# A change to a kernel

A Trainium2 kernel in raw Bass. Each change is traced through the code before it is run; then its result is given, and at the end why.

## The inputs

The reference program's inputs, by name, type and shape:

~~~text
x: float32 [8, 512, 2048]
ctx_4096: float32 [8, 512, 2048]
L0_ffn_W: float32 [2048, 2048]
L0_ffn_bias: float32 [2048]
L0_ffn_A: float32 [16, 16, 2048]
L0_ffn_Bf: float32 [16, 2048, 16]
L0_ffn_coeffs: float32 [16]
L0_ffn_scales: float32 [16]
~~~

## The kernel

This version passes the check below. Parts that the changes do not touch are left out, as marked.

~~~python
from contextlib import ExitStack
import numpy as np
import concourse.bass as bass
from concourse import mybir
F32 = mybir.dt.float32
F16 = mybir.dt.float16
I32 = mybir.dt.int32
ALU = mybir.AluOpType
ACT = mybir.ActivationFunctionType
AX = mybir.AxisListType
T = 128
BATCH, L, D = 8, 512, 2048
TB = L // T
WC = 512
CH = 256
CHUNKS = D // CH
N = BATCH * CHUNKS
SUB = CH // T
XB, VB, LB = 3, 2, 5
LAG, KQ, WR = 14, 4, 3
UNFOLD_FROM = 8
PW, PREPARED = 4, 8
TOPK = int(2 * np.log(L))
KEPT2 = TOPK - 8
NEG = -3.0e38
EPS = 1e-5
ROWS = BATCH * L
TILES = ROWS // T
OT = D // T
DB = D // T
EXPERTS, RANK = 16, 16
ER = EXPERTS * RANK // T
W_SCALE = 2.0 ** 14
H_SCALE = 2.0 ** 10
LAG_SCALE = 2.0 ** 12
EXP_BITS = 0x7F800000
INV_BITS = 0x7F000000
ROOT_BITS = 0x5F3759DF
LINKS, TILE_LINKS, ROOT_LINKS = 12, 9, 14
def position_order():
    p = np.arange(T)
    return np.concatenate([p, 2 * T - 1 - p, 2 * T + p, L - 1 - p])
def lag_order():
    n = np.arange(1, T)
    return np.concatenate([[T], n, [0], 2 * T - n])
def transform_matrices():
    half = 2 * T
    at, lag = np.arange(T) + 0.5, lag_order()
# ... lines 49 to 62 left out
    lags[1][:, 0] = 0
    lags[1][0, 0] = -1
    lags[4][0, :] = 1
    lags[5][:, 0] = -np.cos(np.pi * sums_at)
    lags = lags.transpose(1, 0, 2)
    high = lags.astype(np.float16)
    low = (lags - high).astype(np.float16)
    inv = 2 * np.stack([[np.cos(np.outer(w, lag)), np.sin(np.outer(w, lag))] for w in (cyc, neg)]) / L
    inv[0, 0, 0] /= 2
    inv[0, 1, 0] = np.cos(np.pi * lag) / L
    out = np.stack([m.T / (half * LAG_SCALE) for m in fold])
    out[0][0] /= 2
    out[1][0] /= 2
    return {"fold": signed.transpose(1, 0, 2), "lags": np.stack([high, low], axis=1), "inv": inv.transpose(2, 0, 1, 3),
            "out": out.transpose(1, 0, 2), "ident": np.eye(T), "ident16": np.eye(T).astype(np.float16)}
def lags_of(weights):
    return weights.rearrange("p (h a l) -> p h a l", h=2, a=2)
def at_least(engine, sem, value):
    if isinstance(value, int) and value <= 0:
        return
    engine.wait_ge(sem, value)
def wait_apart(nc, engine, sem, value, cell):
    at_least(engine, sem, value)
    nc.vector.memset(cell, 0.0)
# ... lines 87 to 91 left out
        at = base + 4 * i
# ... lines 93 to 110 left out
        at = base + 3 * i
# ... lines 112 to 120 left out
class Shared:
    def __init__(self, nc, ctx, x, values, consts):
        sb = lambda name, shape, dt=F32: ctx.enter_context(nc.sbuf_tensor(name, shape, dt))
        sem = lambda name: ctx.enter_context(nc.semaphore(name))
        self.x, self.values, self.consts = x, values, consts
# ... lines 126 to 128 left out
        self.inv = sb("inv", [T, 2, 2, 2 * T])
# ... lines 130 to 139 left out
    def load_x(self, sp, n):
        sp.dma_start(self.xs[n % XB][:, :, :], chunk_of(self.x, n)).then_inc(self.x_in[n % XB], 16)
    def load_v(self, sp, n):
        sp.dma_start(self.vs[n % VB][:, :, :], chunk_of(self.values, n)).then_inc(self.v_in[n % VB], 16)
        sp.dma_start(self.last[n % LB][:, :], last_row_of(self.values, n).partition_broadcast(T)
                     ).then_inc(self.last_in[n % LB], 16)
    def load_fold(self, sp):
        sp.dma_start(self.fold[:], self.consts["fold"]).then_inc(self.const_in[0], 16)
    def load_matrices(self, sp):
        for name, dst in (("inv", self.inv), ("lags", self.lags), ("ident16", self.ident16), ("out", self.outm)):
            sp.dma_start(dst[:], self.consts[name]).then_inc(self.const_in[1], 16)
def columns_of(n):
    return slice((n % CHUNKS) * CH, (n % CHUNKS + 1) * CH)
def chunk_of(dram, n):
    return dram[n // CHUNKS, :, columns_of(n)].rearrange("(k p) d -> p k d", p=T)
def parts_of(dram, n):
    return dram[n // CHUNKS, :, :, columns_of(n)].rearrange("k p d -> p k d")
def last_row_of(dram, n):
    return dram[n // CHUNKS, 3 * T, columns_of(n)]
def flow(nc, shared, x, W, A, Bf, coeffs, scales, parts, hrow, bias, whi, wlo, wscale, out):
    x_rows = x.rearrange("b l d -> (b l) d")
    out_rows = out.rearrange("b l d -> (b l) d")
    stat, fold, lag_mat, inv, outm = shared.stat, shared.fold, shared.lags, shared.inv, shared.outm
# ... lines 163 to 165 left out
    with ExitStack() as ctx:
        sb = lambda name, shape, dt=F32: ctx.enter_context(nc.sbuf_tensor(name, shape, dt))
        sem = lambda name: ctx.enter_context(nc.semaphore(name))
# ... lines 169 to 176 left out
        with ExitStack() as early:
            pre = lambda name, shape, dt=F32: early.enter_context(nc.sbuf_tensor(name, shape, dt))
# ... lines 179 to 185 left out
        b_in_sb = w_sb[:, 2:4, :].rearrange("p a d -> p (a d)").rearrange("p (e i r) -> p e i r", e=EXPERTS, i=OT)
        bias_rows = sb("f_bias", [T, D])
        row_hi = sb("f_rowhi", [T, D], F16)
        row_lo = sb("f_rowlo", [T, D], F16)
        w_hi = [sb(f"f_whi{i}", [T, TB, KQ, T], F16) for i in range(WR)]
        w_lo = [sb(f"f_wlo{i}", [T, TB, KQ, T], F16) for i in range(WR)]
        h_hi = [sb(f"f_hhi{i}", [T, KQ, L], F16) for i in range(4)]
        h_lo = [sb(f"f_hlo{i}", [T, KQ, L], F16) for i in range(4)]
        y = [sb(f"f_y{i}", [T, TB, WC]) for i in range(2)]
        scale_sb = [sb(f"f_scale{i}", [T, WC]) for i in range(2)]
        f_bn = sb("f_bn", [T, 4, 6])
        f_mv = sb("f_mv", [T, 2])
        f_veps, f_root, f_sq, f_gain, f_shift = (
            sb(f"f_{name}", [T, 1]) for name in ("veps", "root", "sq", "gain", "shift"))
        rows = [sb(f"a_rows{i}", [T, D]) for i in range(2)]
        row_sums, minus_mean, squares = (sb(f"a_{name}", [T, 2 * TB]) for name in ("row_sums", "minus_mean", "squares"))
        root = sb("a_root", [T, TB])
        s_veps, s_root, s_sq, eps4, three_halves = (
            sb(f"a_s_{name}", [T, TB]) for name in ("veps", "root", "sq", "eps4", "three_halves"))
        bits4 = sb("a_s_bits4", [T, TB], I32)
# ... lines 206 to 212 left out
        prod = sb("a_prod", [T, 4, CH])
# ... lines 214 to 222 left out
        w_row = sb("a_w_row", [T, 2, SUB, L], F16)
# ... lines 224 to 230 left out
        top_a = sb("a_top_a", [T, SUB, 8])
# ... lines 232 to 235 left out
        ps = ctx.enter_context(nc.psum_tensor("a_ps", [T, 4, 2, CH], F32))
        f_ps = ctx.enter_context(nc.psum_tensor("f_ps", [T, TB, WC], F32))
        corr = ps[:, 0:2, :, :].rearrange("p g j c -> p g (j c)")
# ... lines 239 to 259 left out
        odd_joined = sem("a_odd_joined")
# ... lines 261 to 275 left out
        w_turned = sem("a_w_turned")
        w_moved = sem("a_w_moved")
        w_dma = sem("a_w_dma")
# ... lines 279 to 333 left out
        f_gain_done = sem("f_gain_done")
        f_shift_done = sem("f_shift_done")
        h_done = sem("f_h_done")
        hi_done = sem("f_hi_done")
        lo_done = sem("f_lo_done")
        product_mm = sem("f_product_mm")
        y_done = sem("f_y_done")
        scale_in = [sem(f"f_scale_in{i}") for i in range(2)]
        bias_in = sem("f_bias_in")
        bias_out = [sem(f"f_bias_out{i}") for i in range(2)]
        out_out = [sem(f"f_out_out{i}") for i in range(2)]
        block = ctx.enter_context(nc.Block())
        def stats_tile(w):
            if 1 <= w <= 4:
                return w - 1
            if w >= 5 and (w - 5) % CHUNKS < 4 and (w - 5) // CHUNKS < BATCH - 2:
                return TB * ((w - 5) // CHUNKS + 1) + (w - 5) % CHUNKS
            return None
        def closed_batch(w):
            if w == 5:
                return 1
            return (w - 13) // CHUNKS + 2 if w >= 13 and (w - 13) % CHUNKS == 0 and (w - 13) // CHUNKS < BATCH - 2 else None
        def rows_job(w):
            return sum(stats_tile(i) is not None or row_tile(i) is not None for i in range(w % 2, w + 1, 2))
        def row_tile(w):
            if w >= 9 and (w - 9) % CHUNKS < 4 and (w - 9) // CHUNKS < BATCH:
                return TB * ((w - 9) // CHUNKS) + (w - 9) % CHUNKS
            return None
        def product_window(w):
            b, i = divmod(w - LAG, CHUNKS)
            return (b, i) if 0 <= b < BATCH else None
        def folded_once(n):
            return UNFOLD_FROM <= n < LAG
        def turned_by_dma(n):
            at = product_window(n)
            return n < N and at is not None
        def halved_odd(n):
            return turned_by_dma(n)
        def odd_joins(n):
            return SUB * sum(halved_odd(i) for i in range(n))
        def dma_turns(n):
            return sum(turned_by_dma(i) for i in range(n))
        def finished_group(w):
            at = product_window(w - 1)
            return 4 * at[0] + at[1] // 2 if at and at[1] % 2 else None
        @block.sync
        def _(sp):
            def load_x(n):
                if n < N:
                    at_least(sp, q_mm, 2 * (n - XB + 1))
                    shared.load_x(sp, n)
            def load_v(n):
                if n >= N:
                    return
                at_least(sp, v_mm, 2 * (n - VB + 1))
                at_least(sp, z_added, n - LB + 1)
                shared.load_v(sp, n)
            def load_rows(w):
                m, r = stats_tile(w), row_tile(w)
                if m is None and r is None:
                    return
                at_least(sp, rows_done, sum(stats_tile(i) is not None for i in range(w - 1)))
                at_least(sp, lo_done, sum(row_tile(i) is not None for i in range(w - 1)))
                at_least(sp, pw_summed, 2 * min(w - 2, PREPARED))
                source = r if m is None else m + TB
                sp.dma_start(rows[w % 2][:, :], x_rows[source * T:(source + 1) * T, :]).then_inc(rows_in[w % 2], 16)
            def store_parts(n):
                sp.wait_ge(out_moved, n + 1)
                sp.dma_start(parts_of(parts, n), so[:, :, :]).then_inc(parts_out, 16)
            def turn_weights(n):
                at_least(sp, w0_mm, 2 * n)
                for part, written in enumerate((scaled, w_low)):
                    sp.wait_ge(written, SUB * (n + 1))
                    sp.dma_start_transpose(w_lag[:, part, :, :], w_row[:, part, :, :].rearrange("p g l -> p (g l)")
                                           ).then_inc(w_dma, 16)
            def store_x1(w, r):
                sp.wait_ge(row_added[w % 2], 16 * (r // 2 + 1))
                sp.dma_start(out_rows[r * T:(r + 1) * T, :], rows[w % 2][:, :]).then_inc(x1_out, 16)
            def store_h(r):
                sp.wait_ge(hi_done, r + 1)
                sp.dma_start(hrow[0, r * T:(r + 1) * T, :], row_hi[:, :]).then_inc(h_out, 16)
                sp.wait_ge(lo_done, r + 1)
                sp.dma_start(hrow[1, r * T:(r + 1) * T, :], row_lo[:, :]).then_inc(h_out, 16)
            def unit_read(u):
                g, q = u // 4, u % 4
                if u < 0:
                    return
                if q == 3:
                    sp.wait_ge(product_mm, TB * (g + 1))
                else:
                    sp.wait_ge(w_read, 3 * g + q + 1)
            def load_weights(u):
                if u >= 16 * BATCH:
                    return
                unit_read(u - WR)
                o, q = u % 16 // 4, u % 4
                for dst, source in ((w_hi, whi), (w_lo, wlo)):
                    sp.dma_start(dst[u % WR][:, :, :, :].rearrange("p a k o -> p (a k o)"),
                                 source[:, o, q].rearrange("p a k o -> p (a k o)")).then_inc(w_in[u % WR], 16)
            def load_h(b, q):
                if b >= BATCH:
                    return
                unit_read(16 * (b - 1) + 12 + q)
                sp.wait_ge(h_out, 32 * TB * (b + 1))
                cols = slice(q * KQ * T, (q + 1) * KQ * T)
                for dst, part in ((h_hi, 0), (h_lo, 1)):
                    sp.dma_start_transpose(dst[q][:, :, :], hrow[part, b * L:(b + 1) * L, cols]).then_inc(h_in[q], 16)
            def load_bias():
                sp.wait_ge(delta_mm, TB * OT)
                sp.dma_start(bias_rows[:, :], bias.partition_broadcast(T)).then_inc(bias_in, 16)
            def load_scale(g):
                if g >= 4 * BATCH:
                    return
                cols = slice(g % 4 * WC, (g % 4 + 1) * WC)
                at_least(sp, y_done, TB * (g - 1))
                sp.dma_start(scale_sb[g % 2][:, :], wscale[cols].partition_broadcast(T)).then_inc(scale_in[g % 2], 16)
            def load_tile(n):
                if n >= OT:
                    return
                if n < 2:
                    sp.wait_ge(x_bn_done, TB)
                elif n < PW:
                    sp.wait_ge(b_packed, 2 * ER)
                else:
                    sp.wait_ge(p_lo_done, n - PW + 1)
                sp.dma_start(w_sb[:, n % PW, :], W[n * T:(n + 1) * T, :]).then_inc(pw_in[n % PW], 16)
            def turn_high(n):
                sp.wait_ge(p_hi_done, n + 1)
                at_least(sp, p_hi_out, 16 * (n - 1))
                sp.dma_start_transpose(p_hi_t[n % 2][:, :, :], p_hi[n % 2][:, :]).then_inc(p_hi_turned, 16)
            def turn_low(n):
                sp.wait_ge(p_lo_done, n + 1)
                at_least(sp, p_lo_out, 16 * n)
                sp.dma_start_transpose(p_lo_t[:, :, :], p_lo[n % 2][:, :]).then_inc(p_lo_turned, 16)
            def tile_of(dram, n):
                return dram[:, n // TB, :, n % TB].rearrange("p q k o -> p q (k o)")
            def store_high(n):
                sp.wait_ge(p_hi_turned, 16 * (n + 1))
                sp.dma_start(tile_of(whi, n), p_hi_t[n % 2][:, :, :].rearrange("p (q k) o -> p q (k o)", k=KQ)
                             ).then_inc(p_hi_out, 16)
            def store_low(n):
                sp.wait_ge(p_lo_turned, 16 * (n + 1))
                sp.dma_start(tile_of(wlo, n), p_lo_t[:, :, :].rearrange("p (q k) o -> p q (k o)", k=KQ)
                             ).then_inc(p_lo_out, 16)
            def load_first_rows(k, dst):
                sp.dma_start(dst, x_rows[k * T:(k + 1) * T, :]).then_inc(px_in[k], 16)
# ... lines 480 to 486 left out
            shared.load_matrices(sp)
            sp.dma_start(ident, shared.consts["ident"]).then_inc(shared.ident_in, 16)
            shared.load_v(sp, 1)
            shared.load_x(sp, 1)
# ... lines 491 to 504 left out
            for w in range(windows + 1):
# ... lines 506 to 510 left out
                load_x(w + 3)
                if made:
                    turn_high(2 * w - 4)
                if at:
                    load_weights(unit + 2)
                if at and at[1] == 0 and at[0] > 0:
                    for q in range(2, 4):
                        load_h(at[0], q)
                if g is not None:
                    load_scale(g + 2)
                if row_tile(w - 1) is not None:
                    store_h(row_tile(w - 1))
                if w > PREPARED:
                    load_rows(w + 1)
                if at and at[1] == 7:
                    for q in range(2):
                        load_h(at[0] + 1, q)
                if r is not None:
                    store_x1(w, r)
                if made:
                    store_high(2 * w - 4)
                    turn_low(2 * w - 4)
                    load_tile(2 * w - 4 + PW)
                    turn_high(2 * w - 3)
                    store_low(2 * w - 4)
                if w == LAG - 1:
                    sp.wait_ge(p_hi_out, 16 * OT)
                    sp.wait_ge(p_lo_out, 16 * OT)
                    sp.wait_ge(scale_out, 16 * OT)
                    load_weights(0)
                    load_weights(1)
                    load_scale(0)
                    load_scale(1)
                if turned_by_dma(w):
                    turn_weights(w)
                if at:
                    load_weights(unit + 3)
                load_v(w + 3)
                if w == LAG - 1:
                    for q in range(4):
                        load_h(0, q)
                if w == PREPARED:
# ... lines 553 to 562 left out
                if PREPARED + 1 <= w < PREPARED + 1 + TB:
                    for n in range(TB * (w - PREPARED - 1), TB * (w - PREPARED)):
                        sp.dma_start(wscale[n * T:(n + 1) * T].unsqueeze(1), down[:, n:n + 1]).then_inc(scale_out, 16)
                if 1 <= w <= N:
                    store_parts(w - 1)
# ... lines 568 to 573 left out
        def _(pe):
            def fold_matmul(pair, j, k, source):
                return nc.tensor.matmul(ps[:, pair, j, :], fold[:, k, :], source, start=True, stop=True)
            def fold_two(pair, j, terms):
                for i, (k, source) in enumerate(terms):
                    mm = nc.tensor.matmul(ps[:, pair, j, :], fold[:, k, :], source, start=(i == 0), stop=(i == 1))
                return mm
            def values(n):
                pe.wait_ge(v_folded, n + 1)
                at_least(pe, w0_used, 2 * (n - 1))
                if folded_once(n):
                    fold_two(2, 0, ((0, tv[:, 0, :]), (0, tv[:, 1, :])))
                    fold_two(2, 1, ((2, tv[:, 2, :]), (4, tv[:, 3, :]))).then_inc(v_mm, 1)
                    fold_two(3, 0, ((1, tv[:, 2, :]), (1, tv[:, 3, :])))
                    fold_two(3, 1, ((3, tv[:, 0, :]), (5, tv[:, 1, :]))).then_inc(v_mm, 1)
                    return
                v = vs[n % VB]
                fold_matmul(2, 0, 0, v[:, 0, :])
                fold_matmul(2, 1, 2, v[:, 3, :]).then_inc(v_mm, 1)
                fold_matmul(3, 0, 1, v[:, 1, :])
                fold_matmul(3, 1, 3, v[:, 2, :]).then_inc(v_mm, 1)
            def upper(n):
                pe.wait_ge(v_moved, n + 1)
                fold_matmul(2, 0, 0, tv[:, 1, :])
                fold_matmul(2, 1, 2, tv[:, 3, :]).then_inc(u_mm, 1)
                pe.wait_ge(v_patched, n + 1)
                fold_matmul(3, 0, 1, tv[:, 3, :])
                fold_matmul(3, 1, 3, tv[:, 1, :]).then_inc(u_mm, 1)
# ... lines 602 to 630 left out
            def turn_weights(n):
                for part, written in enumerate((scaled, w_low)):
                    turned = ps[:, part, :, :].rearrange("p j c -> p (j c)").bitcast(F16)
                    pe.wait_ge(w_low, SUB * (n + 1))
                    pe.wait_ge(written, SUB * (n + 1))
                    for i in range(SUB * TB):
                        mm = nc.tensor.transpose(turned[:, i * T:(i + 1) * T],
                                                 w_row[:, part, i // TB, i % TB * T:(i % TB + 1) * T],
                                                 shared.ident16[:, :])
                    mm.then_inc(w_turned, 1)
            def upper_lags(n):
                if turned_by_dma(n):
                    pe.wait_ge(w_dma, 32 * dma_turns(n + 1))
                else:
                    pe.wait_ge(w_moved, 2 * (n + 1 - dma_turns(n + 1)))
                lags(0, 1, w1_mm)
            def lower_lags(n):
                if n + 1 < N:
                    pe.wait_ge(q_used, 2 * (n + 2))
                else:
                    pe.wait_ge(out_moved, n)
                lags(2, 0, w0_mm)
            def correlate(n):
                pe.wait_ge(prod_added, 2 * (n + 1))
                at_least(pe, w1_used, 2 * n)
                for g in range(SUB):
                    for cls in range(2):
                        if cls == 1 and halved_odd(n):
                            nc.tensor.matmul(corr[:, g, 2 * T:3 * T], prod[:, 3, g * T:(g + 1) * T],
                                             inv[:, 1, 1, 0:T], start=True, stop=True)
                            mm = nc.tensor.matmul(corr[:, g, 3 * T:4 * T], prod[:, 1, g * T:(g + 1) * T],
                                                  inv[:, 1, 0, T:2 * T], start=True, stop=True)
                            continue
                        for k in range(2):
                            mm = nc.tensor.matmul(corr[:, g, cls * 2 * T:(cls + 1) * 2 * T],
                                                  prod[:, 2 * k + cls, g * T:(g + 1) * T],
                                                  inv[:, cls, k, :], start=(k == 0), stop=(k == 1))
                    mm.then_inc(corr_mm, 1)
            def output(n):
                if n + 2 < N:
                    pe.wait_ge(u_moved, n + 3)
                    pe.wait_ge(u_patched, n + 3)
                else:
                    pe.wait_ge(w0_used, 2 * (n + 1))
                pe.wait_ge(z_added, n + 1)
                for j, z in enumerate((zu, zf)):
                    for i, (k0, s0, k1, s1) in enumerate(((0, 0, 3, 3), (2, 1, 1, 2))):
                        nc.tensor.matmul(ps[:, 2 + j, i, :], outm[:, k0, :], z[:, s0, :], start=True, stop=False)
                        mm = nc.tensor.matmul(ps[:, 2 + j, i, :], outm[:, k1, :], z[:, s1, :], start=False, stop=True)
                    mm.then_inc(out_mm, 1)
            def product(at, i):
                if at is None:
                    return
                b, part = at
                o, k = part // 2, 8 * (part % 2) + i
                q, kq = k // KQ, k % KQ
                u = 16 * b + 4 * o + q
                if kq == 0:
                    pe.wait_ge(w_in[u % WR], 32 * (u // WR + 1))
                    if o == 0:
                        pe.wait_ge(h_in[q], 32 * (b + 1))
                for t in range(TB):
                    if k == 0:
                        at_least(pe, y_done, 16 * b + 4 * o + t - 3)
                    rows_t = slice(t * T, (t + 1) * T)
                    nc.tensor.matmul(f_ps[:, t, :], h_hi[q][:, kq, rows_t], w_hi[u % WR][:, :, kq, :],
                                     start=(k == 0), stop=False)
                    nc.tensor.matmul(f_ps[:, t, :], h_hi[q][:, kq, rows_t], w_lo[u % WR][:, :, kq, :],
                                     start=False, stop=False)
                    mm = nc.tensor.matmul(f_ps[:, t, :], h_lo[q][:, kq, rows_t], w_hi[u % WR][:, :, kq, :],
                                          start=False, stop=(k == DB - 1))
                    if k == DB - 1:
                        mm.then_inc(product_mm, 1)
                if kq == KQ - 1 and k < DB - 1:
                    mm.then_inc(w_read, 1)
            def turn_b(h):
                at_least(pe, b_weighted, h)
                turned_b = f_ps[:, :, :].rearrange("p a (i o) -> p (a i) o", o=T)
                for i in range(OT):
                    if i % 8 == 0:
                        pe.wait_ge(b_packed, 2 * h + i // 8 + 1)
                    packed = b_sb[2 * h + i // 8].rearrange("p a (i o) -> p (a i) o", o=T)
                    mm = nc.tensor.transpose(turned_b[:, i, :], packed[:, i % 8, :], ident)
                mm.then_inc(b_turned, 1)
            def delta(n, j):
                at_least(pe, pw_added, TB * (n - 1) + j + 1)
                for h in range(ER):
                    mm = nc.tensor.matmul(f_ps[:, j, :], bt_sb[:, h, n * T:(n + 1) * T],
                                          a_sb[:, h, j * WC:(j + 1) * WC], start=(h == 0), stop=(h == ER - 1))
                mm.then_inc(delta_mm, 1)
            def fill(w, at, i):
                if i < 3 and 1 <= w <= PREPARED:
                    delta(2 * w - 2, i + 1)
                if 3 <= i < 7 and 1 <= w <= PREPARED:
                    delta(2 * w - 1, i - 3)
                if i == 7 and w < PREPARED:
                    delta(2 * w, 0)
                product(at, i)
            pe.wait_ge(shared.const_in[0], 16)
            values(0)
            upper(0)
            queries(0)
            pe.wait_ge(shared.const_in[1], 16 * 4)
            pe.wait_ge(shared.ident_in, 16)
            turn_b(0)
            for w in range(windows):
                at = product_window(w)
                if 1 <= w <= N:
                    upper_lags(w - 1)
                if w == 1:
                    pe.wait_ge(b_weighted, ER)
                    pe.wait_ge(a_in, 16)
                    fill(0, None, 7)
                fill(w, at, 0)
                if 1 <= w <= N:
                    lower_lags(w - 1)
                fill(w, at, 1)
                fill(w, at, 2)
                if w < N:
                    correlate(w)
                fill(w, at, 3)
                if w + 1 < N:
                    values(w + 1)
                if w == 0:
                    turn_b(1)
                fill(w, at, 4)
                if w + 1 < N:
                    upper(w + 1)
                fill(w, at, 5)
                if 1 <= w <= N:
# ... lines 761 to 769 left out
        def _(act):
            def copy(out, source, **how):
                return nc.scalar.activation(out, source, ACT.Copy, **how)
            def normalise(n):
                if n >= N:
                    return
                act.wait_ge(shared.x_in[n % XB], 16 * (n // XB + 1))
                at_least(act, stat_done, n // CHUNKS)
                gain = stat[:, n // CHUNKS % 2]
                for k in range(TB):
                    op = nc.scalar.activation(xs[n % XB][:, k, :], xs[n % XB][:, k, :], ACT.Identity,
                                              bias=gain[:, 1, k:k + 1], scale=gain[:, 0, k:k + 1])
                op.then_inc(q_normed, 1)
            def double_last(n):
                if n >= N:
                    return
                act.wait_ge(shared.last_in[n % LB], 16 * (n // LB + 1))
                at_least(act, v_lowered, n)
                copy(twice[:, :], last[n % LB][:, :], scale=2.0).then_inc(doubled, 1)
            def raise_upper(n):
                act.wait_ge(w1_used, 2 * (n + 1))
                copy(tu[0:1, 0, :], last[n % LB][0:1, :], scale=L * LAG_SCALE).then_inc(u_raised, 1)
            def raise_lower(n):
                act.wait_ge(w0_used, 2 * (n + 1))
                copy(tf[0:1, 0, :], last[n % LB][0:1, :], scale=L * LAG_SCALE).then_inc(f_raised, 1)
            def statistics(w):
                m = stats_tile(w)
# ... lines 797 to 800 left out
                act.wait_ge(rows_in[w % 2], 16 * rows_job(w))
                copy(row[:, :], row[:, :], accum_out=row_sums[:, k:k + 1]).then_inc(rows_summed, 1)
                act.wait_ge(rows_summed, m + 1)
                copy(minus_mean[:, k:k + 1], row_sums[:, k:k + 1], scale=-1.0 / D).then_inc(mean_known, 1)
                act.wait_ge(mean_known, m + 1)
                nc.scalar.activation(row[:, :], row[:, :], ACT.Square, bias=minus_mean[:, k:k + 1],
                                     accum_out=squares[:, k:k + 1]).then_inc(rows_done, 1)
            def move_spectrum(n, dst, mm, moved, patched):
                act.wait_ge(mm, 2 * n + 1)
                copy(dst[:, 4:6, :], ps[:, 2, :, :])
                copy(dst[:, 0:2, :], ps[:, 2, :, :]).then_inc(moved, 1)
                act.wait_ge(mm, 2 * n + 2)
                copy(dst[:, 2, :], ps[:, 3, 0, :], scale=rows_but_0[:, 0:1])
                copy(dst[:, 3, :], ps[:, 3, 1, :])
                act.wait_ge(moved, n + 1)
                copy(dst[0:1, 4, :], ps[0:1, 3, 0, :]).then_inc(patched, 1)
            def move_values(n):
                at_least(act, w0_used, 2 * (n - 1))
                move_spectrum(n, vk[n % 2], v_mm, v_moved, v_patched)
            def move_upper(n):
                move_spectrum(n, uk[n % 2], u_mm, u_moved, u_patched)
            def move_lags(n):
                at_least(act, w0_mm, 2 * n)
                for part in range(2):
                    act.wait_ge(w_turned, 2 * (n - dma_turns(n)) + part + 1)
                    copy(w_lag[:, part, :, :].rearrange("p i c -> p (i c)"),
                         ps[:, part, :, :].rearrange("p j c -> p (j c)").bitcast(F16)).then_inc(w_moved, 1)
            def part_corr(n):
                at_least(act, out_moved, n - 1)
                for g in range(SUB):
                    act.wait_ge(corr_mm, SUB * n + g + 1)
                    if halved_odd(n):
                        copy(side[:, g, T:2 * T], corr[:, g, 3 * T:4 * T])
                        copy(side[:, g, 0:1], corr[:, g, 2 * T:2 * T + 1]).then_inc(odd_moved, 1)
                    else:
                        copy(side[:, g, :], corr[:, g, 2 * T:4 * T]).then_inc(odd_moved, 1)
            def exponents(n):
                at_least(act, kept, SUB * n)
                for g in range(SUB):
                    act.wait_ge(max_negated, SUB * n + g + 1)
                    act.wait_ge(corr_mm, SUB * (n + 1))
                    nc.scalar.activation(wts[:, g, :], corr[:, g, :], ACT.Exp, bias=minus_max[:, g:g + 1]
                                         ).then_inc(exp_done, 1)
            def copy_far(n):
                for g in range(SUB):
                    act.wait_ge(kept, SUB * n + g + 1)
                    copy(side[:, g, :].rearrange("p (h l) -> p h l", h=2), lags_of(corr[:, g, :])[:, :, 1, :]
                         ).then_inc(far_copied, 1)
            def scale(n):
                at_least(act, w_turned, 2 * (n - dma_turns(n)))
                at_least(act, w_dma, 32 * dma_turns(n))
                for g in range(SUB):
                    act.wait_ge(share_known, SUB * n + g + 1)
                    act.wait_ge(lags_folded, SUB * n + g + 1)
                    copy(w_row[:, 0, g, :], corr[:, g, :], scale=share[:, g:g + 1]).then_inc(scaled, 1)
            def copy_output(n):
                act.wait_ge(out_mm, 2 * (n + 1))
                at_least(act, out_moved, n)
                act.wait_ge(lags_folded, SUB * min(n + 2, N))
                copy(skew[:, :, :], ps[:, 2:4, 1, :]).then_inc(out_copied, 1)
            def row_normalise(w, r):
                act.wait_ge(f_shift_done, r + 1)
                act.wait_ge(x1_out, 16 * (r + 1))
                nc.scalar.activation(rows[w % 2][:, :], rows[w % 2][:, :], ACT.Identity, bias=f_shift[:, 0:1],
                                     scale=f_gain[:, 0:1]).then_inc(h_done, 1)
            def row_high(w, r):
                act.wait_ge(h_done, r + 1)
                at_least(act, h_out, 32 * r)
                copy(row_hi[:, :], rows[w % 2][:, :]).then_inc(hi_done, 1)
            def tile_sums(w, n):
                act.wait_ge(pw_added, TB * (n + 1))
                at_least(act, pw_scale_known, n - 1)
                act.wait_ge(rows_done, w)
                at_least(act, pw_summed, n)
                nc.scalar.activation(rows[w % 2][:, :], w_sb[:, n % PW, :], ACT.Abs, accum_out=sums_w[n % 2][:, :]
                                     ).then_inc(pw_summed, 1)
            def tile_scaled(n):
                q = n % PW
                act.wait_ge(pw_scale_known, n + 1)
                copy(w_sb[:, q, :], w_sb[:, q, :], scale=up[n % 2][:, 0:1]).then_inc(pw_scaled, 1)
            def tile_high(n):
                act.wait_ge(pw_scaled, n + 1)
                at_least(act, p_hi_turned, 16 * (n - 1))
                at_least(act, p_lo_done, n - 1)
                copy(p_hi[n % 2][:, :], w_sb[:, n % PW, :]).then_inc(p_hi_done, 1)
            act.wait_ge(mask_set, 2)
            copy(f_shift[:, :], rows_but_0[:, :]).then_inc(table_loaded, 1)
            double_last(0)
            act.wait_ge(x_link, LINKS + 2)
# ... lines 890 to 938 left out
        def _(pool):
            def pairs(t):
                return t.rearrange("p (a j) c -> p j a c", j=2)
            def add(whole, part, op):
                return nc.gpsimd.tensor_tensor(whole, whole, part, op)
            def fold_values(n):
                if n >= N:
                    return
                v = vs[n % VB]
                pool.wait_ge(shared.v_in[n % VB], 16 * (n // VB + 1))
                at_least(pool, u_mm, 2 * n)
                by_half = pairs(v[:, :, :])
# ... lines 951 to 980 left out
            def add_products(n):
                pool.wait_ge(q_used, 2 * (n + 1))
                add(prod[:, 0:2, :], term[:, 0:2, :], ALU.add).then_inc(prod_added, 1)
                nc.gpsimd.tensor_tensor(prod[:, 2:4, :], term[:, 2:4, :], prod[:, 2:4, :], ALU.subtract
                                        ).then_inc(prod_added, 1)
            def add_upper(n):
                pool.wait_ge(w1_used, 2 * (n + 1))
                add(zu[:, 2:4, :], tu[:, 2:4, :], ALU.subtract)
                pool.wait_ge(u_raised, n + 1)
                add(zu[:, 0:2, :], tu[:, 0:2, :], ALU.add).then_inc(zu_added, 1)
            def add_lower(n):
                pool.wait_ge(w0_used, 2 * (n + 1))
                add(zv[:, 0:2, :], tw[:, 0:2, :], ALU.add)
                add(zv[:, 2:4, :], tw[:, 2:4, :], ALU.subtract).then_inc(z_paired, 1)
                add(zf[:, 2:4, :], tf[:, 2:4, :], ALU.subtract)
                pool.wait_ge(f_raised, n + 1)
                add(zf[:, 0:2, :], tf[:, 0:2, :], ALU.add)
                pool.wait_ge(z_paired, n + 1)
                pool.wait_ge(zu_added, n + 1)
                add(zu[:, 0:2, :], zv[:, 0:2, :], ALU.add)
                add(zu[:, 2:4, :], zv[:, 2:4, :], ALU.add).then_inc(z_added, 1)
            def add_row(w, r):
                pool.wait_ge(rows_in[w % 2], 16 * rows_job(w))
                pool.wait_ge(parts_out, 16 * CHUNKS * (r // TB + 1))
                nc.gpsimd.dma_start(rows[w % 2][:, :], part_rows[r * T:(r + 1) * T, :], accum_op=ALU.add
                                    ).then_inc(row_added[w % 2], 16)
            def row_low(w, r):
                pool.wait_ge(hi_done, r + 1)
                at_least(pool, h_out, 32 * r)
                nc.gpsimd.tensor_tensor(row_lo[:, :], rows[w % 2][:, :], row_hi[:, :], ALU.subtract).then_inc(lo_done, 1)
            def add_bias(r):
                pool.wait_ge(bias_in, 16)
                pool.wait_ge(x1_out, 16 * (r + 1))
                nc.gpsimd.dma_start(out_rows[r * T:(r + 1) * T, :], bias_rows[:, :], accum_op=ALU.add
                                    ).then_inc(bias_out[r % 2], 16)
            def add_group(g):
# ... lines 1017 to 1019 left out
                if g == 4 * BATCH - 1:
                    for t in range(TB):
                        pool.wait_ge(y_done, TB * g + t + 1)
                        nc.gpsimd.dma_start(out[b, t * T:(t + 1) * T, cols], y[g % 2][:, t, :], accum_op=ALU.add
                                            ).then_inc(out_out[g % 2], 16)
                    return
                pool.wait_ge(y_done, TB * (g + 1))
                nc.gpsimd.dma_start(out[b, :, cols].rearrange("(i p) d -> p i d", p=T), y[g % 2][:, :, :],
                                    accum_op=ALU.add).then_inc(out_out[g % 2], 16)
# ... lines 1029 to 1031 left out
            def tile_low(n):
                pool.wait_ge(p_hi_done, n + 1)
                at_least(pool, p_lo_turned, 16 * (n - 1))
                nc.gpsimd.tensor_tensor(p_lo[n % 2][:, :], w_sb[:, n % PW, :], p_hi[n % 2][:, :], ALU.subtract
                                        ).then_inc(p_lo_done, 1)
# ... lines 1037 to 1068 left out
        def _(dve):
            def product(out, a, b):
                return nc.vector.tensor_tensor(out, a, b, ALU.mult)
            def twice_over(spectrum):
                return spectrum.rearrange("p j c -> p (j c)").unsqueeze(1).broadcast_to([T, 2, 2 * CH])
            def paired(blocks):
                return blocks.rearrange("p (a j) c -> p a (j c)", a=2)
            def four_over(spectrum):
                return spectrum.rearrange("p j c -> p (j c)").unsqueeze(1).unsqueeze(1).broadcast_to([T, 2, 2, 2 * CH])
            def both(blocks):
                return blocks.rearrange("p b (a j) c -> p b a (j c)", a=2)
            def multiply_queries(n):
                v = vk[n % 2]
                dve.wait_ge(v_patched, n + 1)
                at_least(dve, corr_mm, SUB * n)
                at_least(dve, kept, SUB * n)
                at_least(dve, z_added, n - 1)
                dve.wait_ge(q_mm, 2 * n + 1)
                product(paired(prod[:, :, :]), twice_over(ps[:, 2, :, :]), paired(v[:, 0:4, :])).then_inc(q_used, 1)
                dve.wait_ge(q_mm, 2 * n + 2)
                product(paired(term), twice_over(ps[:, 3, :, :]), paired(v[:, 2:6, :])).then_inc(q_used, 1)
            def multiply_upper(n):
                u = uk[n % 2]
                at_least(dve, out_mm, 2 * n)
                dve.wait_ge(w1_mm, 2 * n + 1)
                dve.wait_ge(u_patched, n + 1)
                product(paired(zu[:, :, :]), twice_over(ps[:, 0, :, :]), paired(u[:, 0:4, :])).then_inc(w1_used, 1)
                dve.wait_ge(w1_mm, 2 * n + 2)
                product(paired(tu[:, :, :]), twice_over(ps[:, 1, :, :]), paired(u[:, 2:6, :])).then_inc(w1_used, 1)
            def multiply_lower(n):
                at_least(dve, z_added, n)
                dve.wait_ge(w0_mm, 2 * n + 1)
                product(both(zvf[:, :, :, :]), four_over(ps[:, 2, :, :]), both(vu[n % 2][:, :, 0:4, :])
                        ).then_inc(w0_used, 1)
                dve.wait_ge(w0_mm, 2 * n + 2)
                dve.wait_ge(prod_added, 2 * min(n + 2, N))
                product(both(twf[:, :, :, :]), four_over(ps[:, 3, :, :]), both(vu[n % 2][:, :, 2:6, :])
                        ).then_inc(w0_used, 1)
            def part_corr(n):
                for g in range(SUB):
                    dve.wait_ge(odd_moved, SUB * n + g + 1)
                    if halved_odd(n):
                        sines, near, far = corr[:, g, 2 * T + 1:3 * T], side[:, g, 1:T], side[:, g, T + 1:2 * T]
                        nc.vector.tensor_tensor(near, sines, far, ALU.subtract)
                        nc.vector.tensor_tensor(far, sines, far, ALU.add).then_inc(odd_joined, 1)
                        dve.wait_ge(odd_joined, odd_joins(n) + g + 1)
                    even, odd = corr[:, g, 0:2 * T], corr[:, g, 2 * T:4 * T]
                    nc.vector.tensor_tensor(odd, even, side[:, g, :], ALU.subtract)
                    nc.vector.tensor_tensor(even, even, side[:, g, :], ALU.add).then_inc(corr_folded, 1)
            def largest(n):
                for g in range(SUB):
                    wait_apart(nc, dve, corr_folded, SUB * n + g + 1, idle[:, 7 * g:7 * g + 1])
                    nc.vector.max(top_a[:, g, :], corr[:, g, :]).then_inc(top_a_found, 1)
                for g in range(SUB):
                    dve.wait_ge(top_a_found, SUB * n + g + 1)
                    nc.vector.tensor_scalar(minus_max[:, g:g + 1], top_a[:, g, 0:1], -1.0, None, ALU.mult
                                            ).then_inc(max_negated, 1)
            def choose(n):
                for g in range(SUB):
                    wait_apart(nc, dve, exp_done, SUB * n + g + 1, idle[:, 1 + g:2 + g])
                    nc.vector.match_replace(corr[:, g, :], top_a[:, g, :], corr[:, g, :], NEG).then_inc(first_marked, 1)
                for g in range(SUB):
                    wait_apart(nc, dve, first_marked, SUB * n + g + 1, idle[:, 3 + g:4 + g])
                    nc.vector.max(top_b[:, g, :], corr[:, g, :]).then_inc(top_b_found, 1)
                dve.wait_ge(top_b_found, SUB * (n + 1))
                nc.vector.memset(top_b[:, :, KEPT2:8], NEG).then_inc(top_b_cut, 1)
                wait_apart(nc, dve, top_b_cut, n + 1, idle[:, 5:6])
                for g in range(SUB):
                    nc.vector.match_replace(corr[:, g, :], top_b[:, g, :], corr[:, g, :], NEG).then_inc(all_marked, 1)
                for g in range(SUB):
                    dve.wait_ge(all_marked, SUB * n + g + 1)
# ... lines 1140 to 1155 left out
            def weights_low(n):
                for g in range(SUB):
                    dve.wait_ge(scaled, SUB * n + g + 1)
                    dve.wait_ge(lags_folded, SUB * n + g + 1)
                    nc.vector.scalar_tensor_tensor(out=w_row[:, 1, g, :], in0=corr[:, g, :], scalar=share[:, g:g + 1],
                                                   in1=w_row[:, 0, g, :], op0=ALU.mult, op1=ALU.subtract
                                                   ).then_inc(w_low, 1)
# ... lines 1163 to 1191 left out
            def part_output(n):
                dve.wait_ge(out_copied, n + 1)
                at_least(dve, parts_out, 16 * n)
                by_sign = so[:, :, :].rearrange("p (j s) c -> p s j c", s=2)
                even, odd = ps[:, 2:4, 0, :], skew[:, :, :]
                nc.vector.tensor_tensor(by_sign[:, 0], even, odd, ALU.add)
                nc.vector.tensor_tensor(by_sign[:, 1], even, odd, ALU.subtract).then_inc(out_moved, 1)
            def row_statistics(w, r):
                dve.wait_ge(row_added[w % 2], 16 * (r // 2 + 1))
                for j in range(4):
                    op = nc.vector.bn_stats(f_bn[:, j, :], rows[w % 2][:, j * WC:(j + 1) * WC])
                op.then_inc(bn_done, 1)
                wait_apart(nc, dve, bn_done, r + 1, idle[:, 6:7])
                nc.vector.bn_aggr(f_mv[:, :], f_bn[:, :, :].rearrange("p a s -> p (a s)")).then_inc(mv_done, 1)
                dve.wait_ge(mv_done, r + 1)
                nc.vector.tensor_scalar(f_veps[:, :], f_mv[:, 1:2], EPS, None, ALU.add).then_inc(f_var_done, 1)
            def row_gain(r):
                dve.wait_ge(f_var_done, r + 1)
                at_least(dve, h_done, r)
                inverse_root_of_tile(nc, dve, f_veps[:, :], f_root[:, :], f_sq[:, :], f_gain[:, :], H_SCALE, f_link,
                                     TILE_LINKS * r).then_inc(f_gain_done, 1)
                dve.wait_ge(f_gain_done, r + 1)
                nc.vector.tensor_scalar(f_shift[:, :], f_mv[:, 0:1], f_gain[:, 0:1], -1.0, ALU.mult, ALU.mult
                                        ).then_inc(f_shift_done, 1)
            def scale_group(g):
                dve.wait_ge(scale_in[g % 2], 16 * (g // 2 + 1))
                at_least(dve, out_out[g % 2], 16 * (g // 2))
                for t in range(TB):
                    dve.wait_ge(product_mm, TB * g + t + 1)
                    product(y[g % 2][:, t, :], f_ps[:, t, :], scale_sb[g % 2][:, :]).then_inc(y_done, 1)
            def first_statistics(k, source):
                dve.wait_ge(px_in[k], 16)
                for j in range(4):
                    op = nc.vector.bn_stats(x_bn[k][:, j, :], source[:, j * WC:(j + 1) * WC])
                op.then_inc(x_bn_done, 1)
            def first_gain():
                dve.wait_ge(x_bn_done, TB)
                for k in range(TB):
                    op = nc.vector.bn_aggr(x_mv[:, k, :], x_bn[k][:, :, :].rearrange("p a s -> p (a s)"))
# ... lines 1231 to 1240 left out
            def weigh(h):
                dve.wait_ge(b_turned, h + 1)
                by_row = bt_sb[:, h, :].rearrange("e (p i) -> e i p", i=OT)
                nc.vector.tensor_scalar(by_row, f_ps[:, :, :].rearrange("p a (i o) -> p (a i) o", o=T), mix[:, h:h + 1],
                                        None, ALU.mult).then_inc(b_weighted, 1)
            def tile_add(n, j):
                if j == 0:
                    dve.wait_ge(pw_in[n % PW], 16 * (n // PW + 1))
                dve.wait_ge(delta_mm, TB * n + j + 1)
                part = w_sb[:, n % PW, j * WC:(j + 1) * WC]
                nc.vector.tensor_tensor(part, part, f_ps[:, j, :], ALU.add).then_inc(pw_added, 1)
            def tile_scale(n):
                total_w = sums_w[n % 2]
# ... lines 1254 to 1317 left out
def program(nc, x, values, W, bias, A, Bf, coeffs, scales, consts, out):
    parts = nc.dram_tensor("parts_scratch", [BATCH, 4, T, D], F32, kind="Internal").ap()
    hrow = nc.dram_tensor("h_scratch", [2, ROWS, D], F16, kind="Internal").ap()
    whi = nc.dram_tensor("whi_scratch", [T, D // WC, DB // KQ, TB, KQ, T], F16, kind="Internal").ap()
    wlo = nc.dram_tensor("wlo_scratch", [T, D // WC, DB // KQ, TB, KQ, T], F16, kind="Internal").ap()
    wscale = nc.dram_tensor("wscale_scratch", [D], F32, kind="Internal").ap()
    with ExitStack() as ctx:
        shared = Shared(nc, ctx, x, values, consts)
        flow(nc, shared, x, W, A, Bf, coeffs, scales, parts, hrow, bias, whi, wlo, wscale, out)
_INS = ["x", "ctx_4096", "L0_ffn_W", "L0_ffn_bias", "L0_ffn_A", "L0_ffn_Bf", "L0_ffn_coeffs", "L0_ffn_scales"]
def kernel(**inputs):
# ... lines 1329 to 1331 left out
    arrays, args, consts = {}, [], {}
    for name in _INS:
# ... lines 1334 to 1338 left out
        args.append(nc.dram_tensor(f"in_{name}_dram", a.shape, mybir.dt.from_np(a.dtype), kind="ExternalInput").ap())
    for name, a in transform_matrices().items():
        a = np.ascontiguousarray(a if a.dtype == np.float16 else a.astype(np.float32))
        arrays[f"const_{name}_dram"] = a
        consts[name] = nc.dram_tensor(f"const_{name}_dram", a.shape, mybir.dt.from_np(a.dtype), kind="ExternalInput").ap()
    out = nc.dram_tensor("out_0_dram", (BATCH, L, D), F32, kind="ExternalOutput").ap()
# ... lines 1345 to 1348 left out
~~~

## The check

Each version is built for the chip and then run in the instruction-level simulator with its race detector on. The run must end, and the outputs must be finite and agree with the reference within bounds. A version can fail by a data race, a semaphore race, a deadlock, NaN or inf, wrong values, a read of memory that it has not written, or a refusal by the build. The simulator fills memory that was never written with NaN and refuses most reads of bytes that still belong to an earlier tile.

## Change 1, to the kernel above

~~~diff
--- before.py
+++ after.py
@@ -69,11 +69,14 @@
     low = (lags - high).astype(np.float16)
     inv = 2 * np.stack([[np.cos(np.outer(w, lag)), np.sin(np.outer(w, lag))] for w in (cyc, neg)]) / L
     inv[0, 0, 0] /= 2
+    sines = 2 * inv[0, 1, :, 1:T]
+    sines[0] = 0
     inv[0, 1, 0] = np.cos(np.pi * lag) / L
     out = np.stack([m.T / (half * LAG_SCALE) for m in fold])
     out[0][0] /= 2
     out[1][0] /= 2
     return {"fold": signed.transpose(1, 0, 2), "lags": np.stack([high, low], axis=1), "inv": inv.transpose(2, 0, 1, 3),
+            "sines": sines,
             "out": out.transpose(1, 0, 2), "ident": np.eye(T), "ident16": np.eye(T).astype(np.float16)}
 def lags_of(weights):
     return weights.rearrange("p (h a l) -> p h a l", h=2, a=2)
@@ -192,7 +195,8 @@
         h_hi = [sb(f"f_hhi{i}", [T, KQ, L], F16) for i in range(4)]
         h_lo = [sb(f"f_hlo{i}", [T, KQ, L], F16) for i in range(4)]
         y = [sb(f"f_y{i}", [T, TB, WC]) for i in range(2)]
-        scale_sb = [sb(f"f_scale{i}", [T, WC]) for i in range(2)]
+        scale_sb = sb("f_scale", [T, WC])
+        sines = sb("f_sines", [T, WC])[:, 0:T - 1]
         f_bn = sb("f_bn", [T, 4, 6])
         f_mv = sb("f_mv", [T, 2])
         f_veps, f_root, f_sq, f_gain, f_shift = (
@@ -340,6 +344,7 @@
         y_done = sem("f_y_done")
         scale_in = [sem(f"f_scale_in{i}") for i in range(2)]
         bias_in = sem("f_bias_in")
+        sines_in = sem("f_sines_in")
         bias_out = [sem(f"f_bias_out{i}") for i in range(2)]
         out_out = [sem(f"f_out_out{i}") for i in range(2)]
         block = ctx.enter_context(nc.Block())
@@ -369,6 +374,8 @@
             return n < N and at is not None
         def halved_odd(n):
             return turned_by_dma(n)
+        def twice_sines(g):
+            return w_row[:, 1, g, :].bitcast(F32)[:, 1:T]
         def odd_joins(n):
             return SUB * sum(halved_odd(i) for i in range(n))
         def dma_turns(n):
@@ -445,8 +452,8 @@
                 if g >= 4 * BATCH:
                     return
                 cols = slice(g % 4 * WC, (g % 4 + 1) * WC)
-                at_least(sp, y_done, TB * (g - 1))
-                sp.dma_start(scale_sb[g % 2][:, :], wscale[cols].partition_broadcast(T)).then_inc(scale_in[g % 2], 16)
+                at_least(sp, y_done, TB * g)
+                sp.dma_start(scale_sb[:, :], wscale[cols].partition_broadcast(T)).then_inc(scale_in[g % 2], 16)
             def load_tile(n):
                 if n >= OT:
                     return
@@ -517,7 +524,7 @@
                     for q in range(2, 4):
                         load_h(at[0], q)
                 if g is not None:
-                    load_scale(g + 2)
+                    load_scale(g + 1)
                 if row_tile(w - 1) is not None:
                     store_h(row_tile(w - 1))
                 if w > PREPARED:
@@ -537,10 +544,10 @@
                     sp.wait_ge(p_hi_out, 16 * OT)
                     sp.wait_ge(p_lo_out, 16 * OT)
                     sp.wait_ge(scale_out, 16 * OT)
+                    sp.dma_start(sines, shared.consts["sines"]).then_inc(sines_in, 16)
                     load_weights(0)
                     load_weights(1)
                     load_scale(0)
-                    load_scale(1)
                 if turned_by_dma(w):
                     turn_weights(w)
                 if at:
@@ -653,8 +660,17 @@
             def correlate(n):
                 pe.wait_ge(prod_added, 2 * (n + 1))
                 at_least(pe, w1_used, 2 * n)
+                if halved_odd(n):
+                    pe.wait_ge(sines_in, 16)
                 for g in range(SUB):
                     for cls in range(2):
+                        if cls == 0 and halved_odd(n):
+                            for k in range(2):
+                                nc.tensor.matmul(corr[:, g, 0:T + 1], prod[:, 2 * k, g * T:(g + 1) * T],
+                                                 inv[:, 0, k, 0:T + 1], start=(k == 0), stop=(k == 1))
+                            nc.tensor.matmul(corr[:, g, T + 1:2 * T], prod[:, 2, g * T:(g + 1) * T],
+                                             sines, start=True, stop=True)
+                            continue
                         if cls == 1 and halved_odd(n):
                             nc.tensor.matmul(corr[:, g, 2 * T:3 * T], prod[:, 3, g * T:(g + 1) * T],
                                              inv[:, 1, 1, 0:T], start=True, stop=True)
@@ -745,9 +761,9 @@
                 if 1 <= w <= N:
                     lower_lags(w - 1)
                 fill(w, at, 1)
-                fill(w, at, 2)
                 if w < N:
                     correlate(w)
+                fill(w, at, 2)
                 fill(w, at, 3)
                 if w + 1 < N:
                     values(w + 1)
@@ -827,9 +843,13 @@
                          ps[:, part, :, :].rearrange("p j c -> p (j c)").bitcast(F16)).then_inc(w_moved, 1)
             def part_corr(n):
                 at_least(act, out_moved, n - 1)
+                if halved_odd(n):
+                    at_least(act, w_turned, 2 * (n - dma_turns(n)))
+                    at_least(act, w_dma, 32 * dma_turns(n))
                 for g in range(SUB):
                     act.wait_ge(corr_mm, SUB * n + g + 1)
                     if halved_odd(n):
+                        copy(twice_sines(g), corr[:, g, T + 1:2 * T])
                         copy(side[:, g, T:2 * T], corr[:, g, 3 * T:4 * T])
                         copy(side[:, g, 0:1], corr[:, g, 2 * T:2 * T + 1]).then_inc(odd_moved, 1)
                     else:
@@ -1110,7 +1130,9 @@
                     if halved_odd(n):
                         sines, near, far = corr[:, g, 2 * T + 1:3 * T], side[:, g, 1:T], side[:, g, T + 1:2 * T]
                         nc.vector.tensor_tensor(near, sines, far, ALU.subtract)
-                        nc.vector.tensor_tensor(far, sines, far, ALU.add).then_inc(odd_joined, 1)
+                        nc.vector.tensor_tensor(far, sines, far, ALU.add)
+                        nc.vector.tensor_tensor(corr[:, g, T + 1:2 * T], corr[:, g, 1:T], twice_sines(g), ALU.subtract
+                                                ).then_inc(odd_joined, 1)
                         dve.wait_ge(odd_joined, odd_joins(n) + g + 1)
                     even, odd = corr[:, g, 0:2 * T], corr[:, g, 2 * T:4 * T]
                     nc.vector.tensor_tensor(odd, even, side[:, g, :], ALU.subtract)
@@ -1218,7 +1240,7 @@
                 at_least(dve, out_out[g % 2], 16 * (g // 2))
                 for t in range(TB):
                     dve.wait_ge(product_mm, TB * g + t + 1)
-                    product(y[g % 2][:, t, :], f_ps[:, t, :], scale_sb[g % 2][:, :]).then_inc(y_done, 1)
+                    product(y[g % 2][:, t, :], f_ps[:, t, :], scale_sb[:, :]).then_inc(y_done, 1)
             def first_statistics(k, source):
                 dve.wait_ge(px_in[k], 16)
                 for j in range(4):
~~~

### Trace

1. The hunks in order.
 - `transform_matrices`: new constant `sines`, float [128,127], taken from `inv[0,1,:,1:T]` and doubled, row 0 zeroed.
 - SBUF: `f_scale0`/`f_scale1` become `f_scale` and `f_sines`, both [T, WC]; `sines` is columns 0:127.
 - New semaphore `sines_in`; new view `twice_sines(g)` over `w_row[:, 1, g, :]`.
 - `load_scale`: wait goes from `TB*(g-1)` to `TB*g`, with one buffer. The window loop calls `load_scale(g + 1)`, and `load_scale(1)` at w=13 becomes the sines DMA.
 - PE `correlate`: class 0 is split into columns 0:129 and 129:256 when `halved_odd(n)`; `fill(w, at, 2)` moves behind `correlate(w)`.
 - ACT `part_corr`: two waits and one copy per g. DVE `part_corr`: a third join. `scale_group` reads `scale_sb`.

2. Algebra. Is the far half really near minus `2S`? `lag_order()` gives column 0 lag T, columns 1..127 lag n, column 128 lag 0, columns 129..255 lag 2T-n. The name `cyc` and the row `cos(np.pi * lag)` in class 0 indicate frequencies whose product with 2T is a multiple of 2π (their definition lies in left-out lines). Then cosine repeats and sine flips, so column n is C+S and column 128+n is C-S. Row 0 of the sine slot holds the Nyquist cosine, equal at n and 2T-n, so its difference is 0: `sines[0] = 0`. `2 * inv[...]` makes a copy, so the later `inv[0, 1, 0] =` leaves it alone. The sine factor is `prod[:, 2*1+0]`, which is `prod[:, 2]` in the new matmul. DVE computes `corr[1:T] - twice_sines`, the right sign. Values agree up to rounding.

3. PSUM groups. `corr[:, g]` is 512 fp32, one bank. Could a new `start=True` spoil an open group? The Trainium skill's PSUM page says `first_mm` clears the written bits of the whole bank in the quadrants, not the data. Order per g: columns 0:129 with start then stop, then the single sines matmul, then two single class-1 matmuls. Nothing accumulates after a later start, so the clears cost nothing. The four ranges 0:129, 129:256, 256:384 and 384:512 cover the bank. `mm` at `mm.then_inc(corr_mm, 1)` is the last class-1 matmul, and matmuls complete in program order, so `corr_mm` covers the sines one.

4. Operands of the new instructions. The matmul moving operand is SBUF fp32 [128,127], with output 127 columns: shapes match. ACT copies 127 fp32 from PSUM to SBUF. `w_row[:,1,g,:]` is 512 F16 = 1024 bytes; as F32 that is 256 elements, and 1:128 selects 127. Its offset is (1024+512g)*2 bytes, a multiple of 4. The DVE join has one PSUM input, one SBUF input and fp32 PSUM output, which is legal. In DVE `part_corr` the name `sines` is a local of that function and does not disturb PE's closure.

5. `w_row` part 1 as scratch. Who still reads it when ACT writes at n? At n=14, `dma_turns(14)` = 0 (product_window is None below 14), so the waits are `w_turned` 28 and nothing for DMA. Fourteen PE turns at two increments give 28. At n=15: `w_turned` 28 and `w_dma` 32, the two transposes of n=14. At n=63: `dma_turns(63)` = 49, so 28 and 1568. Every earlier reader has finished. The earlier DVE write `weights_low(n-1)` came before those readers through `w_low`.

6. Following use: DVE reads `twice_sines(g)` after `odd_moved` SUB*n+g+1, incremented by ACT's third copy, later in the same strict FIFO. `weights_low(n)` overwrites part 1 later on DVE, after the `odd_joined` wait. The transpose of part 1 waits `w_low`. ACT `scale(n)` writes part 0 only. The new write is fenced on both sides.

7. Do the two new ACT waits close a cycle? Before `correlate(n)` PE runs `upper_lags(n-1)`, which waits `w_dma` 32*dma_turns(n), or for n=14 `w_moved` 28, itself behind `w_turned`. ACT's next wait, `corr_mm`, therefore already implies both values. They add no new edge.

8. DVE join counting. The increment moves from the second to the third tensor_tensor, still one per g, so `odd_joins(n)+g+1` holds: n=14 waits 1, 2; n=15 waits 3, 4. The wait now follows the third write, so `even` columns 129:256 are settled before `odd = even - side`. The three instructions touch disjoint outputs: `near`, `far`, and corr 129:256. The third neither reads `near`/`far` nor overlaps its own input 1:128. ACT has left bank g by `odd_moved`; it works on bank g+1 next. No collision appears.

9. `sines` bytes. First read: PE `correlate(14)` after `sines_in` 16. Written by SP at w=13, after the `p_hi_out`, `p_lo_out` and `scale_out` waits. `f_sines` has the size and place in the allocation order of the old `f_scale1`, whose first DMA stood behind the same three waits; `load_weights(0)` and `(1)`, which stood between, have no effective wait since `unit_read` returns for u<0. Buffers of `early` that share these bytes are released no less strictly. The space total is unchanged. PE cannot hang on it: `fill(14, at, 0)` already waits `w_in` from DMAs issued after it.

10. Single scale buffer. g=0 loads at w=13. At `finished_group` 0, `load_scale(1)` waits `y_done` 4, meaning all reads by `scale_group(0)` are done; the old `load_scale(2)` waited `TB*1` = 4 at that same place, so SP stalls no longer than before. Middle: g=15 loads 16 with wait 64. Last: g=30 loads 31 with wait 124; g=31 returns. DVE `scale_in[g % 2]` expects 16*(g//2+1): g=1 needs 16 on semaphore 1, g=2 needs 32 on semaphore 0. Counts match, and consecutive loads on one semaphore are two groups apart, so no mixed increments.

11. Moved `fill(w, at, 2)`. For w≥14 it is `product(at, 2)` with kq=2: no wait, no increment. For w=1..8 it holds `delta(2w-2, 3)`, waiting `pw_added` 4(2w-3)+4. Could DVE sit in `tile_add(2w-2, 3)` (delta_mm 4(2w-2)+4) before giving PE what `correlate(w)` needs? That is `prod_added` 2(w+1) and `w1_used` 2w. `lower_lags(w-1)`, ahead of both, waits `q_used` 2(w+1), so `multiply_queries(w)` already precedes the moved delta. `add_products(w)` on Pool waits only `q_used` in its own lines. `multiply_upper(w-1)` is fed by `upper_lags(w-1)`, the first PE work of the window. DVE's window loop is left out, so whether `tile_add(2w-2, 3)` stands before `multiply_upper(w-1)` cannot be read. A cycle needs that order; no printed line shows it.

12. Order of `delta_mm` increments: delta(2w-2,3) still follows (2w-2,2) and precedes delta(2w-1,0) in `fill(3)`. Counts keep their meaning. One semaphore is added; the declarations are partly left out, so their number cannot be counted.

13. Weighing. No certain fault emerged. The riskiest new access is ACT's write to `w_row` part 1, closed by `at_least(act, w_dma, 32 * dma_turns(n))` with its `w_turned` partner. The residual risk is a deadlock through the moved delta in the unseen DVE order. The forecast is a pass.

Verdict before the run: it passes the check (chance of passing: 83 in 100).

### Result

The version passed the check. It also gave the right result on a Trainium2 chip.

## Why change 1 passed

A near version was refused by the build:

~~~text
AssertionError: ran out of SBUF while allocating tensor a_top_a (dt.float32[128, 2, 8]); need 64B, have 32B (base=229312, top=229344)
  line 1368, in kernel: program(nc, *args, consts, out)
  line 1349, in program: flow(nc, shared, x, W, A, Bf, coeffs, scales, parts, hrow, bias, whi, wlo, wscale, out)
  line 235, in flow: top_a = sb("a_top_a", [T, SUB, 8])
  line 170, in <lambda>: sb = lambda name, shape, dt=F32: ctx.enter_context(nc.sbuf_tensor(name, shape, dt))
~~~

From that version to this one (the hunks that bear on the fault; one other is left out):

~~~diff
--- before.py
+++ after.py
@@ -196,6 +196,6 @@
         h_lo = [sb(f"f_hlo{i}", [T, KQ, L], F16) for i in range(4)]
         y = [sb(f"f_y{i}", [T, TB, WC]) for i in range(2)]
-        scale_sb = [sb(f"f_scale{i}", [T, WC]) for i in range(2)]
-        sines = sb("f_sines", [T, T - 1])
+        scale_sb = sb("f_scale", [T, WC])
+        sines = sb("f_sines", [T, WC])[:, 0:T - 1]
         f_bn = sb("f_bn", [T, 4, 6])
         f_mv = sb("f_mv", [T, 2])
@@ -453,6 +453,6 @@
                     return
                 cols = slice(g % 4 * WC, (g % 4 + 1) * WC)
-                at_least(sp, y_done, TB * (g - 1))
-                sp.dma_start(scale_sb[g % 2][:, :], wscale[cols].partition_broadcast(T)).then_inc(scale_in[g % 2], 16)
+                at_least(sp, y_done, TB * g)
+                sp.dma_start(scale_sb[:, :], wscale[cols].partition_broadcast(T)).then_inc(scale_in[g % 2], 16)
             def load_tile(n):
                 if n >= OT:
@@ -525,5 +525,5 @@
                         load_h(at[0], q)
                 if g is not None:
-                    load_scale(g + 2)
+                    load_scale(g + 1)
                 if row_tile(w - 1) is not None:
                     store_h(row_tile(w - 1))
@@ -545,9 +545,8 @@
                     sp.wait_ge(p_lo_out, 16 * OT)
                     sp.wait_ge(scale_out, 16 * OT)
-                    sp.dma_start(sines[:, :], shared.consts["sines"]).then_inc(sines_in, 16)
+                    sp.dma_start(sines, shared.consts["sines"]).then_inc(sines_in, 16)
                     load_weights(0)
                     load_weights(1)
                     load_scale(0)
-                    load_scale(1)
                 if turned_by_dma(w):
                     turn_weights(w)
@@ -1242,5 +1241,5 @@
                 for t in range(TB):
                     dve.wait_ge(product_mm, TB * g + t + 1)
-                    product(y[g % 2][:, t, :], f_ps[:, t, :], scale_sb[g % 2][:, :]).then_inc(y_done, 1)
+                    product(y[g % 2][:, t, :], f_ps[:, t, :], scale_sb[:, :]).then_inc(y_done, 1)
             def first_statistics(k, source):
                 dve.wait_ge(px_in[k], 16)
~~~

The place most easily broken is SBUF space. The near version keeps two scale buffers and adds `sines = sb("f_sines", [T, T - 1])`. Its build stops at a later allocation: "ran out of SBUF while allocating tensor a_top_a", "need 64B, have 32B". Per partition, two `[T, WC]` fp32 buffers take 2 × 2048 = 4096 bytes, and the extra tensor adds 127 × 4 = 508. The version that passes allocates one `f_scale` and one `f_sines` of `[T, WC]`, again 4096 bytes, so it adds nothing to the kernel before it. That the 508 bytes used up the room follows from the message and the differing lines; the rule comes from the message.

Giving up a scale buffer is safe only because the load is later: `at_least(sp, y_done, TB * g)` makes SP wait until all four reads of group g-1 are done, and the call becomes `load_scale(g + 1)`. For g = 1 the wait is 4, the value at which the old `load_scale(2)` waited, at the same place. `scale_in[g % 2]` still alternates, so the counts in `scale_group` hold. A single buffer under the old wait was not run.

The `sines` matmul reads only after `pe.wait_ge(sines_in, 16)`. The run on the chip also gave the right result.

The trace in hindsight. Step 9 decided the space question with "The space total is unchanged": 4096 bytes before and after, which is what the near version lacked at 4604. Step 10 justified the single buffer, and its waits 4, 64 and 124 recount correctly. Step 13 named the write to `w_row` as riskiest; step 5 had closed it, with 28 on `w_turned` and 1568 on `w_dma` at n = 63. Step 11 rested on the DVE window loop, which is left out; the pass settles that the moved delta causes no deadlock in this program. Step 2 leaned on the left-out definition of `cyc`; the agreeing outputs support its identity. Step 12 could not count the semaphores; the build accepted them.

To carry over. When a change adds an on-chip tensor to a kernel whose SBUF is nearly full, add up the bytes it adds and frees; if it frees them by going from two buffers to one, check that the reload waits for the last read of the previous group.
